# A change to a kernel

A Trainium2 kernel in Tile. Each change is traced through the code before it is run; then its result is given, and at the end why.

## The inputs

From the reference program:

~~~python
kernel_name = 'mk_conv_preact_d2_conv_nchw96_9f5660'
~~~

The reference program's inputs, by name, type and shape:

~~~text
x: float32 [4, 96, 128, 128]
L0_conv_in_w: float32 [192, 96]
L0_conv_in_b: float32 [192]
L0_conv_dw_w: float32 [192, 1, 3, 3]
L0_conv_dw_b: float32 [192]
L0_conv_x_proj_weight: float32 [4, 8, 192]
L0_conv_dt_projs_weight: float32 [4, 192, 6]
L0_conv_dt_projs_bias: float32 [4, 192]
L0_conv_A_logs: float32 [768, 1]
L0_conv_Ds: float32 [768]
L0_conv_ln_w: float32 [192]
L0_conv_ln_b: float32 [192]
L0_conv_out_w: float32 [96, 192]
L0_conv_out_b: float32 [96]
L1_conv_w_conv2: float32 [96, 96, 3, 3]
L1_conv_aw1: float32 [96, 96, 3, 3]
L1_conv_aw2: float32 [96, 96, 3, 3]
L1_conv_aw3: float32 [96, 96, 3, 3]
L1_conv_w_full: float32 [96, 192, 1, 1]
L1_conv_b_full: float32 [96]
L1_conv_sc1: float32 []
L1_conv_sc2: float32 []
L1_conv_res_coef: float32 []
L1_conv_nc1: float32 []
L1_conv_nc2: float32 []
~~~

## The kernel

This version passes the check below. Parts that the changes do not touch are left out, as marked.

~~~python
import math
from contextlib import ExitStack
import concourse.bass as bass
import concourse.tile as tile
from concourse import mybir
from concourse.masks import make_identity
from concourse._compat import with_exitstack
F32 = mybir.dt.float32
BF16 = mybir.dt.bfloat16
AF = mybir.ActivationFunctionType
ALU = mybir.AluOpType
AX = mybir.AxisListType
PSUM = bass.MemoryType.PSUM
DRAM = bass.MemoryType.DRAM
C = 96
H = W = 128
L = H * W
CH = 512
NCH = L // CH
R = CH // W
RANK = 6
NK = 4
# ... lines 23 to 26 left out
PW = W + 1
# ... lines 28 to 38 left out
KI = 60
KS = 2 * KI
SN = 1024
NS = L // SN
RS = SN // W
UW = 16
NU = W // UW
ZR = 8
# ... lines 47 to 49 left out
PARTS = [(0, 0, 0, 0, 128), (0, 128, 1, 0, 64), (1, 0, 1, 64, 64), (1, 64, 2, 0, 128)]
@with_exitstack
def kernel_body(
# ... lines 53 to 60 left out
    dt_wT: bass.AP,
# ... lines 62 to 66 left out
    out_wT: bass.AP,
# ... lines 68 to 77 left out
):
    nc = tc.nc
    NB = x.shape[0]
    const = ctx.enter_context(tc.tile_pool(name="const", bufs=1))
    small = ctx.enter_context(tc.tile_pool(name="small", bufs=2))
    dram = ctx.enter_context(tc.tile_pool(name="dram", bufs=2, space=DRAM))
    def load(src, name):
        t = const.tile(list(src.shape), F32, name=name, tag=name)
        nc.sync.dma_start(t, src)
        return t
    def load_inner(src, name, pool=const):
        t = pool.tile([128, 2] + list(src.shape[2:]), F32, name=name, tag=name)
        for p, j, c0, c1, at in ((0, 0, 0, 96, 0), (96, 1, 0, 32, 0), (0, 1, 32, 96, 1), (64, 1, 32, 96, 1)):
            nc.gpsimd.dma_start(t[p : p + c1 - c0, at], src[c0:c1, j])
        return t
    xpw = const.tile([128, 2, 32], F32, name="xpw", tag="xpw")
    with tc.tile_pool(name="wx", bufs=1) as wx:
        xpi = load_inner(x_projT, "xpi", wx)
        for o in range(2):
            for to, of, n in ((0, 0, 6), (6, 8, 6), (12, 6, 2), (14, 14, 2)):
                nc.vector.tensor_copy(
                    xpw[:, :, 16 * o + to : 16 * o + to + n],
                    xpi[:, :, 32 * o + of : 32 * o + of + n],
                )
    def load_groups(src, name):
        t = const.tile([128, 3, NK], F32, name=name, tag=name)
        for _, ch, g, p, n in HALVES:
            j, c = divmod(ch, C)
            nc.gpsimd.dma_start(t[p : p + n, g], src[c : c + n, :, j])
# ... lines 107 to 110 left out
    lnw = load(ln_w, "lnw")
    lnb = load(ln_b, "lnb")
    outb = load(out_b, "outb")
    bful = load(b_full, "bful")
    gmean = load(group_mean, "gmean")
    scal = const.tile([C, 5], F32, name="scal", tag="scal")
    nc.sync.dma_start(scal, scalars.partition_broadcast(C))
    sc1, sc2, res, nc1, nc2 = (scal[:, i : i + 1] for i in range(5))
    ident = const.tile([C, C], F32, name="ident", tag="ident")
    make_identity(nc, ident)
    pick = const.tile([64, 32], BF16, name="pick", tag="pick")
    for q in range(2):
        at = 32 * q + 16
        nc.vector.tensor_copy(pick[:, q::2], ident[0:64, at : at + 16])
    def filled(value, name, n=C, p=C):
        t = const.tile([p, n], F32, name=name, tag=name)
# ... lines 127 to 130 left out
    mean192 = filled(1.0 / (2 * C), "mean192")
    zeros = filled(0.0, "zeros", PW + 4)
    patches = const.tile([128, 1], F32, name="patches", tag="patches")
    nc.vector.memset(patches, 1.0)
    for p in (W // 3, 2 * (W // 3) + 1):
        nc.sync.dma_start(patches[p : p + 1], zeros[0:1, 0:1])
    signs = const.tile([128, 1], F32, name="signs", tag="signs")
    nc.vector.memset(signs[64:96], 1.0)
    nc.vector.memset(signs[96:128], -1.0)
    eps = const.tile([128, 1], F32, name="eps", tag="eps")
    nc.vector.memset(eps, LN_EPS)
    def col(name, width=1):
        return small.tile([C, width], F32, name=name, tag=name)
    def rsqrt(dst, var):
        t = col("rsq")
        nc.vector.tensor_scalar(t, var, GN_EPS, None, ALU.add)
        nc.scalar.activation(t, t, AF.Sqrt)
        nc.vector.reciprocal(dst, t)
    def combine(ps, stats, mat, name):
        n = stats.shape[0]
        mv = small.tile([n, 2], F32, name=f"mv{n}", tag=f"mv{n}")
        nc.vector.bn_aggr(mv, stats)
        p1 = bank(ps)[:n, 0:2]
        nc.tensor.matmul(p1, lhsT=mat, rhs=mv, start=True, stop=True)
        r = small.tile([n, 2], F32, name=name, tag=name)
        nc.vector.tensor_copy(r, p1)
        d2 = small.tile([n, 1], F32, name=f"d2{n}", tag=f"d2{n}")
        nc.vector.tensor_sub(d2, mv[:, 0:1], r[:, 0:1])
        nc.vector.tensor_mul(d2, d2, d2)
        p2 = bank(ps)[:n, 0:2]
        nc.tensor.matmul(p2[:, 0:1], lhsT=mat, rhs=d2, start=True, stop=True)
        nc.vector.tensor_add(r[:, 1:2], r[:, 1:2], p2[:, 0:1])
        return r, mv
    negA = const.tile([128, 3, NK], F32, name="negA", tag="negA")
    nc.scalar.activation(negA, al, AF.Exp)
    nc.vector.tensor_scalar(negA, negA, -1.0, None, ALU.mult)
    dsum = const.tile([128, 3], F32, name="dsum", tag="dsum")
    nc.vector.tensor_reduce(dsum, dsk, AX.X, ALU.add)
    def split3(pool, src, shape):
        pieces = []
        for i in range(3):
            t = pool.tile(shape, BF16, name=f"piece{i}", tag=f"piece{i}")
            nc.scalar.copy(t, src)
            if i < 2:
# ... lines 175 to 225 stand in the diff
        n = 1
        for d in shape[1:]:
            n *= d
        t = bank(ps)[: shape[0], :n]
        return t if len(shape) == 2 else t.rearrange("p (a b) -> p a b", b=shape[2])
    def co_run(left, right, pace):
        owed = 0.0
        for cost in left:
            owed += cost * pace
            while owed > 0:
                got = next(right, 0)
                if got == 0:
                    return
                if got is None:
                    owed = 0.0
                    break
                owed -= got
    class Later:
        def __init__(self):
            self.queue = []
        def __call__(self, f, chunks=0):
            self.queue.append((chunks, f))
        def tick(self):
            due = [f for k, f in self.queue if k == 0]
            self.queue = [(k - 1, f) for k, f in self.queue if k]
            for f in due:
                f()
        def flush(self):
            while self.queue:
                self.tick()
# ... lines 256 to 258 left out
        before = {}
# ... lines 260 to 276 left out
    def project_weights(pool):
        ws = []
        with tc.tile_pool(name="wq", bufs=1, side="left") as pq:
            for k, parts in enumerate(STACK):
                n = (128, 128, C + KK + 1)[k]
                m = 3 if k < 2 else 1
                w = pool.tile([n, m, 2 * C], F32, name=f"wp{k}")
                raw = pq.tile([n, 2 * C], F32, name=f"raw{k}")
                for p, c0, c1, dh, d in parts:
                    q = p + c1 - c0
                    nc.sync.dma_start(raw[p:q], in_wT[c0:c1])
                    src = dw_wT[3 * dh : 3 * dh + 3] if k < 2 else dw_wT[6 + d : 7 + d]
                    nc.sync.dma_start(w[p:q], src.partition_broadcast(q - p))
                if k == 2:
                    nc.sync.dma_start(raw[C : C + KK], in_b[0].partition_broadcast(KK))
                    nc.sync.dma_start(w[C : C + KK, 0], dw_wT)
                    nc.gpsimd.dma_start(
                        w[n - 1 : n, 0].rearrange("p (j c) -> p j c", j=2),
                        dw_b.rearrange("c j -> j c").unsqueeze(0),
                    )
                    nc.sync.dma_start(
                        raw[n - 1 : n].rearrange("p (j c) -> p j c", j=2),
                        ones[0:1].unsqueeze(1).to_broadcast([1, 2, C]),
                    )
                nc.vector.tensor_scalar(raw, raw, 0.5, None, ALU.mult)
                nc.vector.tensor_mul(w, w, raw.unsqueeze(1).to_broadcast([n, m, 2 * C]))
                ws.append(w)
            one = pq.tile([128, PW], F32, name="one")
            nc.vector.memset(one, 1.0)
            nc.vector.memset(one[:, 0:1], 0.0)
            where = dram.tile([1, (H + 2) * PW + 4], F32, name="where", bufs=1)
            nc.sync.dma_start(where[:, 0:PW], zeros[0:1, 0:PW])
            nc.sync.dma_start(
                where[0, PW : (H + 1) * PW].rearrange("(h w) -> h w", w=PW), one
            )
            nc.sync.dma_start(where[:, (H + 1) * PW :], zeros[0:1])
            taps = dram.tile([KK + 1, H * PW], F32, name="taps", bufs=1)
            for t in range(KK):
                at = (t // 3) * PW + t % 3
                nc.sync.dma_start(taps[t : t + 1], where[:, at : at + H * PW])
            nc.vector.memset(one, 1.0)
            nc.sync.dma_start(taps[KK].rearrange("(h w) -> h w", w=PW), one)
        return ws, taps
    def image_stats(b, pool):
        stats = pool.tile([C, NCH, 6], F32, name=f"stats{b % 2}", tag=f"stats{b % 2}")
        def run(p2, ahead):
            xf = x[b].rearrange("c h w -> c (h w)")
            tiles = []
            for i in range(NCH + ahead - 1):
                if i < NCH:
                    tiles.append(p2.tile([C, CH], F32, name="xst", bufs=ahead))
                    nc.sync.dma_start(tiles[-1], xf[:, bass.ts(i, CH)])
                yield 0.7
                if i >= ahead - 1:
                    nc.vector.bn_stats(stats[:, i - ahead + 1], tiles.pop(0))
                yield 0.7
        return stats, run
    def project(b, weights, stats, beside, zb, xdt, xbc, ps):
        ws, taps = weights
        SP = ZR * PW + 2
        last = H // ZR - 1
        with tc.tile_pool(name="a2", bufs=2, side="left") as p2:
            beside = beside(p2, 1) if beside else iter(())
            later, parts = Later(), {}
            y0s = []
            for i in range(2):
                y = p2.tile([128, SP + 2 * PW], F32, name=f"y0{i}", bufs=1)
                nc.gpsimd.memset(y[0:C], 0.0)
                y0s.append(y)
            def strip_in(s):
# ... lines 347 to 350 left out
                rows = y[0:C, 0 : (ZR + 2) * PW].rearrange("p (h w) -> p h w", w=PW)
# ... lines 352 to 355 left out
            ahead = strip_in(0)
# ... lines 357 to 396 left out
            def tick(cost):
                later.tick()
                for e in by_table[:]:
                    e[0] -= 1
                    if e[0] < 0:
                        by_table.remove(e)
                        e[1]()
                return cost
            def rows_out(z1, z2, s):
# ... lines 406 to 427 left out
                def store():
                    for q in range(2):
                        sl = slice((2 * s + q) * CH, (2 * s + q + 1) * CH)
# ... lines 431 to 440 left out
            def cols_out(rp, s):
# ... lines 442 to 455 left out
                def store():
                    h = (s - HS + 1) * ZR
                    for dst, r, n in ((xdt, 0, 12), (xbc, 12, 4)):
                        for i in range(3):
                            to = dst[1, i].rearrange("r (w h) -> w r h", h=H)
# ... lines 461 to 479 left out
            ys = stacked(0, *ahead)
            later.flush()
            before = None
            for s in range(last + 1):
# ... lines 484 to 486 left out
                for q in range(3):
                    pz = bank(ps)
                    for i, (k, d) in enumerate(terms):
# ... lines 490 to 504 left out
                        if i == 2 and q == 0 and s < last:
                            ahead = strip_in(s + 1)
                        if i == 4:
                            next(beside, None)
                    to = z1[:, :, q * R : (q + 1) * R] if q < 2 else z2
# ... lines 510 to 522 left out
                ys = nxt
# ... lines 524 to 536 left out
        nc.scalar.activation(dst, src, AF.Softplus, bias=bias)
    def ssm_scan(zb, xdt, xbc, yms, ready):
        with (
            tc.tile_pool(name="b1", bufs=1, side="right") as p1,
            tc.tile_pool(name="bps", bufs=1, space=PSUM, side="right") as ps,
        ):
# ... lines 543 to 564 left out
            def rows_in(n):
# ... lines 566 to 568 left out
                sl = slice(lows(n) * SN, (lows(n) + 2) * SN)
                imgs = images(g)
                xr = p1.tile([KS, 2 * SN], BF16, name="xr", bufs=4)
                for a, img in enumerate(imgs):
                    at = a * KI
                    r = k // 2 * RANK
                    src = xdt[img][k % 2, :, r : r + RANK, sl]
# ... lines 576 to 578 left out
                    src = xbc[img][k % 2, :, r : r + 2, sl]
# ... lines 580 to 610 left out
            def deltas(n):
# ... lines 612 to 618 left out
                xr = pairs[n - n % 2]["xr"]
                at = (c - lows(n - n % 2)) * SN
                for half in range(2):
                    pd = ps.tile([128, CH], F32, name="pd", bufs=2)
                    sl = slice(at + half * CH, at + half * CH + CH)
# ... lines 624 to 628 left out
            def softplus_of(n):
# ... lines 630 to 632 left out
                for half in range(2):
                    to = live[n]["dl"][:, bass.ts(half, CH)]
# ... lines 635 to 641 left out
            def spread(n, q, half):
                xr = pairs[n - n % 2]["xr"]
                p = ps.tile([128, CH], F32, name="pBC", bufs=3)
                at = (steps[n][3] - lows(n - n % 2)) * SN + half * CH
                nc.tensor.matmul(
                    p,
                    lhsT=wbc[0 : xr.shape[0], steps[n][0] % 3, q],
                    rhs=xr[:, at : at + CH],
# ... lines 650 to 655 left out
            def times_u(n):
# ... lines 657 to 659 left out
                if first:
                    sl = y[:, bass.ts(c, SN)]
                    nc.scalar.activation(
                        as_u(n, sl), u_view(n), AF.Copy, scale=dsum[:, g % 3 : g % 3 + 1]
# ... lines 664 to 666 left out
            def times_b(n, half):
                p = live[n]["B", half]
                nc.vector.tensor_mul(p, live[n]["dl"][:, bass.ts(half, CH)], p)
            def scan(n, half):
                _, k, i = steps[n][:3]
                h, p = live[n]["dA"][:, bass.ts(half, CH)], live[n]["B", half]
                back = k >= 2
                at = 0 if back else CH - 1
                if half != halves(n)[0]:
                    o = (1 - half) * CH + at
                    init = live[n]["dA"][:, o : o + 1]
                elif i:
                    o = 0 if back else SN - 1
# ... lines 680 to 682 left out
                if back:
                    h, p = h[:, ::-1], p[:, ::-1]
                nc.vector.tensor_tensor_scan(h, h, p, init, ALU.mult, ALU.add)
            def times_c(n, half):
                sl = bass.ts(half, CH)
                nc.vector.tensor_mul(
                    live[n]["dl"][:, sl], live[n]["dA"][:, sl], live[n]["C", half]
                )
            def into_y(n):
                g, k, _, c, _, last = steps[n]
                v = yviews[k % 2][:, c * RS : (c + 1) * RS]
                t = live[n]["dl"]
                nc.gpsimd.tensor_add(
                    v, v, t.rearrange("p (a b) -> p a b", b=W)
                )
                if last:
                    stores.append((channels(yms, g)[:, bass.ts(c, SN)], y[:, bass.ts(c, SN)]))
                live.pop(n - 2, None)
            def store():
                while stores:
                    nc.sync.dma_start(*stores.pop())
            def there(n):
                g, k, _, c = steps[n][:4]
                return all(ready.get(i, 0) > (c if k == 0 else NS - 1) for i in images(g))
# ... lines 707 to 724 left out
            for n in range(total):
                while not there(min(n + 8, total - 1)):
                    yield None
                one, two = halves(n)
                spread(n, 1, one)
                spread(n, 0, two)
                times_b(n, one)
                scan(n, one)
                times_c(n, one)
# ... lines 734 to 740 left out
                if n % 2 == 0:
                    while by_table:
                        by_table.pop(0)[1]()
                spread(n, 1, two)
                if n + 1 < total:
                    spread(n + 1, 0, halves(n + 1)[0])
                deltas(n + 4)
                times_b(n, two)
                scan(n, two)
                times_c(n, two)
                store()
                if n:
                    into_y(n - 1)
                if n % 2 == 0:
                    rows_in(n + 6)
                yield 2.6
            store()
            into_y(total - 1)
            store()
    def ssm_output(b, yms, xnew, stats, ps, side):
# ... lines 761 to 783 stand in the diff
                                pm[32 * g : 32 * g + 32],
                                lhsT=mean192[:, 0:32],
                                rhs=(y, sq)[g % 2][:, j, bass.ts(g // 2, CH)],
# ... lines 787 to 846 stand in the diff
        a = col("rstd1")
        rsqrt(a, gs[:, 1:2])
        m = col("m1")
        nc.vector.tensor_sub(m, mv[:, 0:1], gs[:, 0:1])
        nc.vector.tensor_mul(m, m, a)
        pt = bank(ps)[:C, 0:1]
        nc.tensor.matmul(pt, lhsT=mean96, rhs=m, start=True, stop=True)
        shift0 = col("b1")
        nc.vector.scalar_tensor_tensor(shift0, gs[:, 0:1], a, pt, ALU.mult, ALU.add)
        nc.vector.tensor_scalar(shift0, shift0, -1.0, None, ALU.mult)
        nc.vector.memset(cnt, 0.0)
        nc.vector.scalar_tensor_tensor(
            cnt[:, 3, 0:1], mv[:, 0:1], a, shift0, ALU.mult, ALU.add
        )
        t = col("t1")
        nc.vector.tensor_mul(t, a, a)
        nc.vector.tensor_mul(t, t, mv[:, 1:2])
        nc.vector.scalar_tensor_tensor(
            cnt[:, 4, 0:1], cnt[:, 3, 0:1], cnt[:, 3, 0:1], t, ALU.mult, ALU.add
        )
        nc.vector.tensor_scalar(cnt[:, 3:5, 0], cnt[:, 3:5, 0], float(L), None, ALU.mult)
        with tc.tile_pool(name="n2", bufs=2, side=side) as p2:
            def piece(t):
                y = p2.tile([C, SN], F32, name="xn")
                nc.sync.dma_start(y, xnew[:, bass.ts(t, SN)])
                return y
            later = Later()
            ahead = piece(0)
            for i in range(NS):
# ... lines 876 to 891 stand in the diff
            pt = bank(ps)[:C, 0:5]
            nc.tensor.matmul(pt, lhsT=ones, rhs=c5, start=True, stop=True)
            g5 = col("g5", 5)
            nc.vector.tensor_copy(g5, pt)
            num, s1, s2 = col("num", 2), col("s1", 2), col("s2", 2)
            for d, at, of in ((num, 0, None), (s1, 1, 3), (s2, 2, 4)):
                nc.vector.tensor_copy(d[:, 0:1], g5[:, at : at + 1])
                if of is None:
                    nc.vector.tensor_scalar(
                        d[:, 1:2], g5[:, 0:1], -1.0, TOTAL, ALU.mult, ALU.add
                    )
                else:
                    nc.vector.tensor_sub(d[:, 1:2], g5[:, of : of + 1], g5[:, at : at + 1])
            inv = col("inv", 2)
            nc.vector.reciprocal(inv, num)
            avg, navg = col("avg", 2), col("navg", 2)
            nc.vector.tensor_mul(avg, s1, inv)
            nc.vector.tensor_scalar(navg, avg, -1.0, None, ALU.mult)
            var = col("var", 2)
            nc.vector.tensor_mul(var, s1, avg)
            nc.vector.tensor_sub(var, s2, var)
            nc.vector.tensor_scalar(var, var, 1.0 / TOTAL, 0.0, ALU.mult, ALU.max)
            sa = col("a", 2)
            rsqrt2 = col("rsqrt2", 2)
            nc.vector.tensor_scalar(rsqrt2, var, LN_EPS, None, ALU.add)
            nc.scalar.activation(rsqrt2, rsqrt2, AF.Sqrt)
            nc.vector.reciprocal(rsqrt2, rsqrt2)
            nc.vector.tensor_scalar(sa, num, 1.0 / TOTAL, None, ALU.mult)
            nc.scalar.activation(sa, sa, AF.Sqrt)
# ... lines 921 to 923 left out
            scale = col("scale", 2)
            nc.vector.tensor_add(scale, sa, scal[:, 0:2])
            rs, rh, half = col("rs", 2), col("rh", 2), col("half", 2)
            nc.vector.tensor_scalar(half, scal[:, 3:5], 0.5, None, ALU.mult)
            nc.vector.tensor_mul(rs, half, sa)
            nc.vector.tensor_mul(rh, half, shift)
            nc.vector.tensor_scalar(rs, rs, res, None, ALU.add)
# ... lines 931 to 934 left out
            nc.vector.reciprocal(ia, a)
            nc.vector.tensor_add(low[:, 0:1], rs[:, 1:2], ia)
            nc.vector.tensor_add(low[:, 1:2], rh[:, 1:2], bful)
            nc.vector.tensor_mul(ia, ia, shift0)
            nc.vector.tensor_sub(low[:, 1:2], low[:, 1:2], ia)
            keep.update(up=up, low=low, a=a, b=shift0, scale=scale, shift=shift)
            ahead = piece(0)
            for i in range(NS):
                y = ahead
                if i + 1 < NS:
                    ahead = piece(i + 1)
                nc.scalar.activation(y, y, AF.Identity, scale=a, bias=shift0)
                v = y.rearrange("p (h w) -> p h w", w=W)
                for side_, m in ((0, x1d), (1, x2d)):
                    h = p2.tile([C, RS, PW], F32, name=f"half{side_}")
                    nc.gpsimd.memset(h[:, :, 0:1], 0.0)
                    to = h[:, :, 1:PW]
                    nc.scalar.activation(
                        to, v, AF.Identity,
                        scale=scale[:, side_ : side_ + 1], bias=shift[:, side_ : side_ + 1],
                    )
                    op = ALU.is_le if side_ else ALU.is_gt
                    later(lambda to=to, v=v, op=op: nc.vector.scalar_tensor_tensor(
                        to, v, 0.0, to, op, ALU.mult
                    ))
                    at = (i * RS + 1) * PW
                    later(lambda m=m, at=at, h=h: nc.sync.dma_start(
                        m[:, at : at + RS * PW], h.rearrange("p h w -> p (h w)")
                    ), 1)
                later.tick()
                yield 3.5
            later.flush()
    def new_map(name):
        m = dram.tile([C, (H + 2) * PW + 4], F32, name=name, tag=name, bufs=1)
        nc.sync.dma_start(m[:, 0:PW], zeros[:, 0:PW])
        nc.sync.dma_start(m[:, (H + 1) * PW :], zeros[:, 0 : PW + 4])
        return m
    def products_weights(wt, v, s):
        nc.vector.tensor_copy(wt[:, :, 0:2], v[:, :, 0:3:2])
        nc.vector.tensor_add(s, v[:, :, 0], v[:, :, 2])
        nc.vector.tensor_scalar(s, s, 0.5, None, ALU.mult)
        for i, sign in ((2, 0.5), (3, -0.5)):
            nc.vector.scalar_tensor_tensor(wt[:, :, i], v[:, :, 1], sign, s, ALU.mult, ALU.add)
    def pair_weights():
        four, nine = [], []
        with tc.tile_pool(name="wq", bufs=1, side="left") as pw:
            for i, pair in enumerate(((aw1, aw3), (aw2, w_conv2))):
                g = pw.tile([C, 3, 3, 2, C], F32, name="g")
                for j, src in enumerate(pair):
                    v = src.rearrange("c (h w) o -> c h w o", w=3)
# ... lines 985 to 987 left out
                wt = pw.tile([C, 3, 4, 2 * C], F32, name="wt")
                s = pw.tile([C, 3, 2 * C], F32, name="s")
                products_weights(wt, g, s)
                for made, t in ((four, wt), (nine, g)):
                    wd = dram.tile(
# ... lines 993 to 997 left out
    def stacked_weights(pool, wd, name):
# ... lines 999 to 1001 left out
        w3 = pool.tile([32 * k, n], F32, name=f"{name}3", tag=f"{name}3")
# ... lines 1003 to 1006 left out
        for i in range(k):
            nc.sync.dma_start(w3[32 * i : 32 * i + 32], wd[64:96, 2, i])
# ... lines 1009 to 1011 left out
        tiles = [pool.tile([128, CR * PW + 4], F32, name=f"y{i}", tag=f"y{i}") for i in range(3)]
# ... lines 1013 to 1016 left out
        at = (r0 + 2) * PW
# ... lines 1018 to 1024 left out
        def of(t, k, p0=0, p1=128):
# ... lines 1026 to 1046 left out
    def products(ps, jobs, ws, later):
        w1, w2, w3 = ws
# ... lines 1049 to 1103 left out
    class Taps:
# ... lines 1105 to 1112 left out
        def flat(self, m):
            return self.rings[m].rearrange("p r i w -> p (r i w)")
        def rows(self, m, r0, r, c0):
            i = r0 // 3 % self.slots
            v = self.rings[m][:, 0 : min(3, r), i : i + (r + 2) // 3, c0:PW]
            return v.rearrange("p r i w -> p i r w")
# ... lines 1119 to 1137 left out
        def multiplied(self, g, ks, kept):
# ... lines 1139 to 1148 left out
            sl = self.sm.rearrange("p t o -> p (t o)")[:, k0 * C : k1 * C]
# ... lines 1150 to 1173 left out
        def weights(self, watd):
# ... lines 1175 to 1178 left out
            flat = self.sm.rearrange("p t o -> p (t o)")
# ... lines 1180 to 1198 left out
    def first_32(img, m, v, c0, r, k):
        r0, r = r
        def f():
            if m:
                for i in range(v.shape[1]):
                    nc.vector.bn_stats(img.c2a[96:128, k + i], v[96:128, i])
                to = img.c2d[0:32, r0 * W : (r0 + r) * W]
            else:
                to = img.vd[0:32, (r0 + 1) * PW : (r0 + 1 + r) * PW]
            to = to.rearrange("c (h w) -> c h w", h=r)
# ... lines 1209 to 1211 left out
    def other_64(img, m, t, parts, chunks, k):
        def f():
# ... lines 1214 to 1217 left out
            for q, (r0, r) in enumerate(chunks):
                if m:
                    to = img.c2d[32:96, r0 * W : (r0 + r) * W]
                else:
                    to = img.vd[32:96, (r0 + 1) * PW : (r0 + 1 + r) * PW]
                nc.sync.dma_start(to, t[64 * q : 64 * q + 64, : to.shape[1]])
        return f
    def pair_sets(img, taps, later, pool, rows, inputs, convolve):
# ... lines 1226 to 1229 left out
        for s, chunks in enumerate(strips_of(rows)):
            for m in (0, 1):
                read = []
                for q, (r0, r) in enumerate(chunks):
# ... lines 1234 to 1236 left out
                    to = [(0, 128, taps.rows(m, r0, r, 1), r)]
# ... lines 1238 to 1249 left out
                if rs == [rows, rows]:
                    to = [(0, 128, by_threes(v, rows), rows)]
                else:
                    to = [
# ... lines 1254 to 1260 left out
    def attention(img, ps):
        with (
            tc.tile_pool(name="d1", bufs=1, side="left") as p1,
            tc.tile_pool(name="d2", bufs=2, side="left") as p2,
            tc.tile_pool(name="d3", bufs=3, side="left") as p3,
        ):
# ... lines 1267 to 1273 left out
            def load(c):
                if c < len(todo):
                    m, rows = todo[c]
# ... lines 1277 to 1302 left out
            for c in range(len(todo) - 2 * len(strips), len(todo)):
# ... lines 1304 to 1306 left out
                to = by_threes(oc.rearrange("p (h w) -> p h w", w=W), r)
                def out(oc=oc, to=to, r0=r0, r=r, k=k):
                    for i in range(to.shape[1]):
                        v = oc[:, i * 3 * W : min(i * 3 + 3, r) * W]
                        nc.vector.bn_stats(img.ost[:, k + i], v)
                    nc.sync.dma_start(img.od[:, r0 * W : (r0 + r) * W], oc)
# ... lines 1313 to 1315 left out
    def direct_maps(img, ps):
        img.mapped = True
        with (
            tc.tile_pool(name="g1", bufs=1, side="left") as p1,
            tc.tile_pool(name="g2", bufs=2, side="left") as p2,
            tc.tile_pool(name="g3", bufs=3, side="left") as p3,
# ... lines 1322 to 1361 left out
                def out():
                    for p, e, v, r in to:
                        of = pc[p:e, : r * W].rearrange("p (h w) -> p h w", w=W)
                        nc.scalar.copy(v, by_threes(of, r))
                    later(then)
# ... lines 1367 to 1373 left out
    def attn_output(img, ps, side):
        keep = img.keep
        up, low, scale, shift = (keep[n] for n in ("up", "low", "scale", "shift"))
        ob = out[img.b].rearrange("c h w -> c (h w)")
        with (
            tc.tile_pool(name="f1", bufs=1, side=side) as p1,
            tc.tile_pool(name="f3", bufs=2, side=side) as p3,
        ):
# ... lines 1382 to 1386 left out
            for mv, st, p, e, k in (
                (mva, img.c2a, 96, 128, 4 * n - 1),
                (mvb, img.c2b, 0, 64, 2 * n),
                (mvb, img.c2b, 64, 128, 2 * n - 1),
            ):
                v = st[p:e, :k].rearrange("p c s -> p (c s)")
                nc.vector.bn_aggr(mv[p:e], v)
            halves = ((mva[96:128], m96[96:128]), (mvb, mrows[img.mapped]))
            def over(n):
                pt = bank(ps)[:, 0:n]
# ... lines 1397 to 1411 left out
            nc.vector.tensor_scalar(w1, wful[:, 0], ro, None, ALU.mult)
            w2 = p1.tile([C, C], F32, name="w2")
            nc.vector.tensor_scalar(w2, wful[:, 1], r2, None, ALU.mult)
            pt = bank(ps)[:C, 0:1]
# ... lines 1416 to 1418 left out
            def loads(t):
                got = []
                for name, src in (("o", img.od), ("c2", img.c2d), ("xx", img.xnew)):
                    y = p3.tile([C, SN], F32, name=name)
                    nc.sync.dma_start(y, src[:, bass.ts(t, SN)])
                    got.append(y)
                return got
            ahead = loads(0)
            for t in range(NS):
                o, c2, xx = ahead
                if t + 1 < NS:
                    ahead = loads(t + 1)
                nc.scalar.activation(
                    xx, xx, AF.Identity, scale=keep["a"], bias=keep["b"]
                )
                x1 = p3.tile([C, SN], F32, name="x1")
                nc.scalar.activation(x1, xx, AF.Identity, scale=scale[:, 0:1], bias=shift[:, 0:1])
                nc.vector.scalar_tensor_tensor(x1, xx, 0.0, x1, ALU.is_gt, ALU.mult)
                nc.vector.scalar_tensor_tensor(
                    c2, c2, s2[0:C, 0:1], x1, ALU.subtract, ALU.mult
                )
                e = p3.tile([C, SN], F32, name="e")
                nc.scalar.activation(e, xx, AF.Identity, scale=up[:, 0:1], bias=up[:, 1:2])
                nc.vector.scalar_tensor_tensor(e, xx, 0.0, e, ALU.is_gt, ALU.mult)
                nc.vector.scalar_tensor_tensor(e, xx, low[:, 0:1], e, ALU.mult, ALU.add)
                for h in range(2):
                    sl = bass.ts(h, CH)
                    pf = part(ps, C, CH)
                    nc.tensor.matmul(pf, lhsT=w1, rhs=o[:, sl], start=True, stop=False)
                    nc.tensor.matmul(pf, lhsT=w2, rhs=c2[:, sl], start=False, stop=True)
                    nc.vector.scalar_tensor_tensor(e[:, sl], pf, lb, e[:, sl], ALU.add, ALU.add)
                    yield 2.6
                nc.sync.dma_start(ob[:, bass.ts(t, SN)], e)
    class Image:
        def __init__(self, b):
            self.b = b
            self.xnew, self.c2d, self.od = (
                dram.tile([C, L], F32, name=n) for n in ("xnew", "c2d", "od")
            )
            self.watd = dram.tile([C, 3, 4, C], F32, name="watd")
            self.x1d, self.x2d, self.vd = maps[b % 2]
            n = NSTRIP
            self.stats, self.c2a, self.c2b, self.ost = (
# ... lines 1462 to 1466 left out
            self.cnt = istats[b % 2].tile([C, 5, NS], F32, name="cnt", tag="cnt")
            self.keep = {}
            self.mapped = False
        def norm(self, yms, ps, side):
            yield from ssm_output(self.b, yms, self.xnew, self.stats, ps, side)
            yield from split_norm(
                self.xnew, self.x1d, self.x2d, self.stats, self.keep, self.cnt, ps, side
# ... lines 1474 to 1482 left out
    zb, yms = (
        [dram.tile(shape, F32, name=f"{n}{p}", tag=f"{n}{p}", bufs=1) for p in range(npair)]
        for n, shape in (("zb", [2, 2 * C, NU, H, UW]), ("yms", [2, 2 * C, L]))
    )
    xdt, xbc = (
        [
            dram.tile([2, 3, n, L], BF16, name=f"{m}{b}", tag=f"{m}{b}", bufs=1)
            for b in range(NB)
        ]
        for m, n in (("xdt", 2 * RANK), ("xbc", 4))
    )
    ready = {}
    by_table = []
    def projections(images, weights, stats, wp, ps):
        for b in images:
            beside = None
            if b + 1 < NB:
                stats[b + 1], beside = image_stats(b + 1, wp)
            yield from project(
                b, weights, stats[b], beside, zb[b // 2][b % 2], xdt[b], xbc[b], ps
            )
            ready[b] = H // ZR
    early = ExitStack()
# ... lines 1506 to 1516 stand in the diff
            co_run(left, last, pace)
            drain(left)
    four, nine = pair_weights()
# ... lines 1520 to 1529 stand in the diff
    early.close()
    istats.append(ctx.enter_context(tc.tile_pool(name="istats1", bufs=1, side="left")))
    const = ctx.enter_context(tc.tile_pool(name="const2", bufs=1, side="left"))
    wful = load(w_full, "wful")
    m96 = filled(1.0 / C, "m96", 128, 128)
    mrows = []
    for i, rows in enumerate((CR * NSTRIP, H // 2 + 1)):
        mrows.append(const.tile([128, 128], F32, name=f"mrows{i}", tag=f"mrows{i}"))
        nc.vector.memset(mrows[i][0:64], rows / (H * C))
        nc.vector.memset(mrows[i][64:128], (H - rows) / (H * C))
    psl = ctx.enter_context(tc.tile_pool(name="psa", bufs=6, space=PSUM, side="left"))
    psr = ctx.enter_context(tc.tile_pool(name="psr", bufs=2, space=PSUM, side="right"))
    wp = ctx.enter_context(tc.tile_pool(name="wpairs", bufs=1, side="left"))
    pairs = [stacked_weights(wp, wd, f"wd{i}") for i, wd in enumerate(four)]
    for b in range(NB):
        light = []
        if b:
            light.append(imgs[b - 1].close(psr, "right"))
        if b + 1 < NB:
            imgs[b + 1] = Image(b + 1)
            light.append(imgs[b + 1].norm(yms[(b + 1) // 2][(b + 1) % 2], psr, "right"))
        light = chain(*light)
        left = imgs[b].attend(psl)
        co_run(left, light, 0.5 if b else 1.5)
        drain(left)
        drain(light)
    drain(imgs[NB - 1].close(psr, "right"))
def _laid_out(inputs):
# ... lines 1558 to 1569 left out
    for at, k in ((0, 0), (8, 2), (32, 1), (40, 3)):
# ... lines 1571 to 1573 left out
    d = {
# ... lines 1575 to 1580 left out
        "dt_wT": arr("L0_conv_dt_projs_weight").transpose(2, 0, 1),
        "dt_b": halves(arr("L0_conv_dt_projs_bias")),
        "a_logs": halves(arr("L0_conv_A_logs").reshape(NK, 2 * C)),
        "ds": halves(arr("L0_conv_Ds").reshape(NK, 2 * C)),
        "ln_w": halves(arr("L0_conv_ln_w")),
        "ln_b": halves(arr("L0_conv_ln_b")),
        "out_wT": arr("L0_conv_out_w").T.reshape(2, C, C).transpose(1, 0, 2),
# ... lines 1588 to 1620 left out
~~~

## The check

Each version is built for the chip and then run in the instruction-level simulator with its race detector on. The run must end, and the outputs must be finite and agree with the reference within bounds. A version can fail by a data race, a semaphore race, a deadlock, NaN or inf, wrong values, a read of memory that it has not written, or a refusal by the build. The simulator fills memory that was never written with NaN and refuses most reads of bytes that still belong to an earlier tile. Tile gives a tile its slot at its first write; tiles of one tag take their slots in the order in which the code first writes them, while other ready work may be reordered; a deadlock over slots is found when the kernel is built.

## Change 1, to the kernel above

~~~diff
--- before.py
+++ after.py
@@ -175,51 +175,55 @@
                 nc.vector.tensor_sub(src, src, t)
             pieces.append(t)
         return pieces
-    wdt = const.tile([KS, 3, NK, 128], BF16, name="wdt", tag="wdt")
-    wbc = const.tile([KS, 3, 2, 128], BF16, name="wbc", tag="wbc")
-    with tc.tile_pool(name="w0", bufs=1) as w0:
-        wf = w0.tile([RANK, NK, 2 * C], F32, name="wf")
-        nc.gpsimd.dma_start(wf, dt_wT)
-        one = w0.tile([3, 128], BF16, name="one")
-        nc.vector.memset(one, 1.0)
-        nc.vector.memset(wdt, 0.0)
-        nc.vector.memset(wbc, 0.0)
-        flat = "p k c -> p (k c)"
-        pieces = split3(w0, wf.rearrange(flat), [RANK, NK * 2 * C])
-        for img, ch, g, p, n in PARTS:
-            row = img * KI if g == 1 else 0
-            for w in range(3):
-                src = pieces[w].rearrange("p (k c) -> p k c", k=NK)[:, :, ch : ch + n]
-                for i in range(3):
-                    at = row + w * 18 + i * RANK
-                    nc.gpsimd.dma_start(wdt[at : at + RANK, g, :, p : p + n], src)
-            for q in range(2):
-                at = row + 54 + q
-                nc.gpsimd.dma_start(wbc[at : at + 5 : 2, g, q, p : p + n], one[:, :n])
-    outws = const.tile([C, 2, C], F32, name="outws", tag="outws")
-    outbs = const.tile([C, 1], F32, name="outbs", tag="outbs")
-    with (
-        tc.tile_pool(name="w3", bufs=1) as w3,
-        tc.tile_pool(name="ps0", bufs=1, space=PSUM) as ps0,
-    ):
-        outw = w3.tile([C, 2, C], F32, name="outw")
-        nc.sync.dma_start(outw, out_wT)
-        for j in range(2):
-            nc.vector.tensor_scalar(
-                outws[:, j], outw[:, j], lnw[:, j : j + 1], None, ALU.mult
-            )
-        pb = ps0.tile([C, 1], F32, name="pb")
-        for j in range(2):
-            nc.tensor.matmul(
-                pb, lhsT=outw[:, j], rhs=lnb[:, j : j + 1], start=(j == 0), stop=(j == 1)
-            )
-        nc.vector.tensor_add(outbs, pb, outb)
-        pw = ps0.tile([C, C], F32, name="pw")
-        for j in range(2):
-            nc.tensor.matmul(
-                pw, lhsT=mean192, rhs=outws[:, j], start=(j == 0), stop=(j == 1)
-            )
-        nc.vector.tensor_sub(outws, outws, pw.unsqueeze(1).to_broadcast([C, 2, C]))
+    def scan_weights():
+        wdt = const.tile([KS, 3, NK, 128], BF16, name="wdt", tag="wdt")
+        wbc = const.tile([KS, 3, 2, 128], BF16, name="wbc", tag="wbc")
+        with tc.tile_pool(name="w0", bufs=1) as w0:
+            wf = w0.tile([RANK, NK, 2 * C], F32, name="wf")
+            nc.gpsimd.dma_start(wf, dt_wT)
+            one = w0.tile([3, 128], BF16, name="one")
+            nc.vector.memset(one, 1.0)
+            nc.vector.memset(wdt, 0.0)
+            nc.vector.memset(wbc, 0.0)
+            flat = "p k c -> p (k c)"
+            pieces = split3(w0, wf.rearrange(flat), [RANK, NK * 2 * C])
+            for img, ch, g, p, n in PARTS:
+                row = img * KI if g == 1 else 0
+                for w in range(3):
+                    src = pieces[w].rearrange("p (k c) -> p k c", k=NK)[:, :, ch : ch + n]
+                    for i in range(3):
+                        at = row + w * 18 + i * RANK
+                        nc.gpsimd.dma_start(wdt[at : at + RANK, g, :, p : p + n], src)
+                for q in range(2):
+                    at = row + 54 + q
+                    nc.gpsimd.dma_start(wbc[at : at + 5 : 2, g, q, p : p + n], one[:, :n])
+        return wdt, wbc
+    def output_weights():
+        outws = const.tile([C, 2, C], F32, name="outws", tag="outws")
+        outbs = const.tile([C, 1], F32, name="outbs", tag="outbs")
+        with (
+            tc.tile_pool(name="w3", bufs=1) as w3,
+            tc.tile_pool(name="ps0", bufs=1, space=PSUM) as ps0,
+        ):
+            outw = w3.tile([C, 2, C], F32, name="outw")
+            nc.sync.dma_start(outw, out_wT)
+            for j in range(2):
+                nc.vector.tensor_scalar(
+                    outws[:, j], outw[:, j], lnw[:, j : j + 1], None, ALU.mult
+                )
+            pb = ps0.tile([C, 1], F32, name="pb")
+            for j in range(2):
+                nc.tensor.matmul(
+                    pb, lhsT=outw[:, j], rhs=lnb[:, j : j + 1], start=(j == 0), stop=(j == 1)
+                )
+            nc.vector.tensor_add(outbs, pb, outb)
+            pw = ps0.tile([C, C], F32, name="pw")
+            for j in range(2):
+                nc.tensor.matmul(
+                    pw, lhsT=mean192, rhs=outws[:, j], start=(j == 0), stop=(j == 1)
+                )
+            nc.vector.tensor_sub(outws, outws, pw.unsqueeze(1).to_broadcast([C, 2, C]))
+        return outws, outbs
     def bank(ps):
         return ps.tile([128, CH], F32, name="bank", tag="bank")
     def part(ps, *shape):
@@ -761,23 +765,21 @@
         with tc.tile_pool(name="c2", bufs=2, side=side) as p2:
             xb = x[b].rearrange("c h w -> c (h w)")
             ym = yms.rearrange("(j p) l -> p j l", j=2)
+            rd = dram.tile([L], F32, name="rd")
             later = Later()
+            ys, near = {}, {}
             def load_y(c):
-                y = p2.tile([C, 2, SN], F32, name="y")
-                nc.sync.dma_start(y, ym[:, :, bass.ts(c, SN)])
-                return y
-            mq = [p2.tile([128, H], F32, name=f"mq{i}", bufs=1) for i in range(2)]
-            ahead = load_y(0)
-            for c in range(NS):
-                y = ahead
-                if c + 1 < NS:
-                    ahead = load_y(c + 1)
-                sq = p2.tile([C, 2, SN], F32, name="rx")
-                nc.scalar.activation(sq, y, AF.Square)
-                later.tick()
-                yield 1.0
-                def sums(c=c, y=y, sq=sq):
-                    pm = bank(ps)
+                if c < NS:
+                    ys[c] = p2.tile([C, 2, SN], F32, name="y", bufs=3)
+                    nc.sync.dma_start(ys[c], ym[:, :, bass.ts(c, SN)])
+            def deviations(c):
+                y = ys[c]
+                sq = p2.tile([C, 2, SN], F32, name="sq", bufs=1)
+                st = p2.tile([128, CH], F32, name="st", bufs=1)
+                mq = p2.tile([RS, 2, W], F32, name="mq")
+                m, q = mq[:, 0], mq[:, 1]
+                pm = bank(ps)
+                def sums():
                     for j in range(2):
                         for g in range(4):
                             nc.tensor.matmul(
@@ -787,60 +789,67 @@
                                 start=(j == 0),
                                 stop=(j == 1),
                             )
-                    st = p2.tile([128, CH], F32, name="st")
-                    n = SN // W
-                    def out():
-                        for i in range(2):
-                            nc.sync.dma_start(
-                                mq[i][n * c : n * c + n], st[32 * i : 32 * i + 65 : 64]
+                    later(lambda: nc.scalar.copy(st, pm))
+                    later(rows, 1)
+                def rows():
+                    for i in range(2):
+                        nc.sync.dma_start(mq[:, i], st[32 * i : 32 * i + 65 : 64])
+                    later(inverse, 1)
+                def inverse():
+                    nc.vector.tensor_mul(m, m, m)
+                    nc.vector.tensor_sub(q, q, m)
+                    nc.vector.tensor_scalar(q, q, 0.0, None, ALU.max)
+                    nc.scalar.activation(q, q, AF.Sqrt, bias=eps[0:RS])
+                    nc.vector.reciprocal(q, q)
+                    later(back)
+                def back():
+                    to = rd[bass.ts(c, SN)]
+                    nc.sync.dma_start(to.rearrange("(p f) -> p f", f=W), q)
+                    near[c] = p2.tile([C, 2, SN], F32, name="rx")
+                    nc.sync.dma_start(near[c][:, 1], xb[:, bass.ts(c, SN)])
+                    later(lambda: nc.sync.dma_start(near[c][:, 0], to.partition_broadcast(C)))
+                nc.scalar.activation(sq, y, AF.Square)
+                later(sums)
+            load_y(0)
+            load_y(1)
+            yield 2.0
+            for c in range(NS + 1):
+                if c < NS:
+                    deviations(c)
+                later.tick()
+                yield 1.4
+                later.tick()
+                yield 1.4
+                if c:
+                    y = ys.pop(c - 1)
+                    rx = near.pop(c - 1)
+                    t = y[:, 0]
+                for h in range(2):
+                    if c:
+                        po = part(ps, C, CH)
+                        sl = bass.ts(h, CH)
+                        for j in range(2):
+                            nc.tensor.matmul(
+                                po, lhsT=outws[:, j], rhs=y[:, j, sl],
+                                start=(j == 0), stop=(j == 1),
                             )
-                    later(lambda: nc.scalar.copy(st, pm))
-                    later(out, 1)
-                later(sums)
+                        def scaled(t=t, po=po, sl=sl, rx=rx, at=2 * c - 2 + h):
+                            nc.vector.tensor_mul(t[:, sl], po, rx[:, 0, sl])
+                            nc.vector.scalar_tensor_tensor(
+                                t[:, sl], t[:, sl], outbs, rx[:, 1, sl], ALU.add, ALU.add
+                            )
+                            nc.vector.bn_stats(stats[:, at], t[:, sl])
+                        later(scaled)
+                        if h:
+                            to = xnew[:, bass.ts(c - 1, SN)]
+                            later(lambda t=t, to=to: nc.sync.dma_start(to, t), 1)
+                    later.tick()
+                    yield 1.4
                 later.tick()
-                yield 1.0
-            ahead = load_y(0)
-            later.flush()
-            m, q = mq
-            nc.vector.tensor_mul(m, m, m)
-            nc.vector.tensor_sub(q, q, m)
-            nc.vector.tensor_scalar(q, q, 0.0, None, ALU.max)
-            nc.scalar.activation(q, q, AF.Sqrt, bias=eps)
-            nc.vector.reciprocal(q, q)
-            yield 3.0
-            rd = dram.tile([L], F32, name="rd")
-            nc.sync.dma_start(rd.rearrange("(p f) -> p f", f=W), q)
-            def load_r(c):
-                rx = p2.tile([C, 2, SN], F32, name="rx")
-                nc.sync.dma_start(rx[:, 0], rd[bass.ts(c, SN)].partition_broadcast(C))
-                nc.sync.dma_start(rx[:, 1], xb[:, bass.ts(c, SN)])
-                return rx[:, 0], rx[:, 1]
-            near = load_r(0)
-            yield 3.0
-            for c in range(NS):
-                y, (rb, xc) = ahead, near
-                if c + 1 < NS:
-                    ahead, near = load_y(c + 1), load_r(c + 1)
-                t = p2.tile([C, SN], F32, name="xo")
-                for h in range(2):
-                    po = part(ps, C, CH)
-                    sl = bass.ts(h, CH)
-                    for j in range(2):
-                        nc.tensor.matmul(
-                            po, lhsT=outws[:, j], rhs=y[:, j, sl], start=(j == 0), stop=(j == 1)
-                        )
-                    def scaled(t=t, po=po, sl=sl, rb=rb, xc=xc, at=2 * c + h):
-                        nc.vector.tensor_mul(t[:, sl], po, rb[:, sl])
-                        nc.vector.scalar_tensor_tensor(
-                            t[:, sl], t[:, sl], outbs, xc[:, sl], ALU.add, ALU.add
-                        )
-                        nc.vector.bn_stats(stats[:, at], t[:, sl])
-                    later(scaled)
-                    if h:
-                        to = xnew[:, bass.ts(c, SN)]
-                        later(lambda t=t, to=to: nc.sync.dma_start(to, t), 1)
-                    later.tick()
-                    yield 2.3
+                yield 1.4
+                later.tick()
+                load_y(c + 2)
+                yield 1.4
             later.flush()
     def split_norm(xnew, x1d, x2d, stats, keep, cnt, ps, side):
         gs, mv = combine(ps, stats.rearrange("p c s -> p (c s)"), gmean, "gs1")
@@ -876,16 +885,17 @@
                 y = ahead
                 if i + 1 < NS:
                     ahead = piece(i + 1)
+                r = p2.tile([C, SN], F32, name="xr")
+                nc.scalar.activation(
+                    r, y, AF.Relu, scale=a, bias=shift0, accum_out=cnt[:, 1, i : i + 1]
+                )
+                later(lambda y=y, r=r, i=i: nc.vector.tensor_scalar(
+                    y, r, 0.0, None, ALU.is_gt, ALU.add, accum_out=cnt[:, 0, i : i + 1]
+                ))
                 z = p2.tile([C, SN], F32, name="xz")
-                nc.scalar.activation(z, y, AF.Identity, scale=a, bias=shift0)
-                later(lambda y=y, z=z, i=i: nc.vector.tensor_scalar(
-                    y, z, 0.0, None, ALU.is_gt, ALU.add, accum_out=cnt[:, 0, i : i + 1]
-                ))
-                r = p2.tile([C, SN], F32, name="xr")
-                nc.scalar.activation(r, z, AF.Relu, accum_out=cnt[:, 1, i : i + 1])
-                nc.scalar.activation(r, r, AF.Square, accum_out=cnt[:, 2, i : i + 1])
+                nc.scalar.activation(z, r, AF.Square, accum_out=cnt[:, 2, i : i + 1])
                 later.tick()
-                yield 3.5
+                yield 2.4
             later.flush()
             c5 = col("c5", 5)
             nc.vector.tensor_reduce(c5, cnt, AX.X, ALU.add)
@@ -1506,11 +1516,13 @@
     psl = early.enter_context(tc.tile_pool(name="psl", bufs=3, space=PSUM, side="left"))
     last = ssm_scan(zb, xdt, xbc, yms, ready)
     with tc.tile_pool(name="wp", bufs=1, side="left") as wp:
-        weights = project_weights(wp)
         stats = {}
         stats[0], run = image_stats(0, wp)
         with tc.tile_pool(name="a0", bufs=4, side="left") as p2:
             drain(run(p2, 4))
+        weights = project_weights(wp)
+        wdt, wbc = scan_weights()
+        outws, outbs = output_weights()
         first = len(traced())
         for images, pace in (([0], 0.25), ([1], 0.75), ([2, 3], 1.35)):
             left = projections(images, weights, stats, wp, psl)
@@ -1520,10 +1532,10 @@
     istats = [ctx.enter_context(tc.tile_pool(name="istats0", bufs=1, side="left"))]
     imgs = {0: Image(0)}
     left = imgs[0].norm(yms[0][0], psl, "left")
-    co_run(left, last, 1.2)
+    co_run(left, last, 0.25)
     drain(left)
     left = direct_maps(imgs[0], psl)
-    co_run(left, last, 0.75)
+    co_run(left, last, 0.95)
     drain(left)
     drain(last)
     in_order(first)
~~~

### Trace

1. Hunks in order.
 - Hunk 1 wraps the `wdt`/`wbc` and `outws`/`outbs` construction in `scan_weights()` and `output_weights()`, which return them. Pools `w0`, `w3` and `ps0` now open at call time.
 - Hunk 2 rewrites `ssm_output` from two passes to one pipelined pass. Tags: `y` (3 slots), `sq` (1), `st` (1), `mq` ([RS,2,W], 2), `rx` (2); `xo` is gone.
 - Hunk 3 is the unchanged `sums` matmuls plus the rest of that pipeline (`rows`, `inverse`, `back`, `scaled`).
 - Hunk 4, in `split_norm`, takes Relu straight from `y`, counts from `r`, and squares into `xz`.
 - Hunk 5 calls `image_stats` first, then the three weight builders.
 - Hunk 6 changes paces 1.2 to 0.25 and 0.75 to 0.95.

2. Names in hunk 1. Are `wdt`, `wbc`, `outws`, `outbs` bound before use? `ssm_scan` and `ssm_output` read them as free variables of `kernel_body`. `last = ssm_scan(...)` only creates a generator; its body starts at the first `next` inside `co_run`, after `wdt, wbc = scan_weights()`. The norm runs later still. `const` is rebound to `const2` only after `early.close()`, so both builders use the original pool.

3. PSUM at the new place. `psl` holds three banks and `ps0` adds `pb` and `pw`: 5 of 8. `bps` has `pd` 2 and `pBC` 3 in the printed lines and opens only once the scan starts, after the `with` of `ps0` has closed. 3 + 5 = 8 fits as before. `w0` and `w3` nest above `wp` and close first, and `b1` is not open then. `mean192`, `lnw`, `lnb`, `outb` are written above.

4. `later` timing. `tick` runs entries with k == 0 and decrements the rest, then the callbacks append. So `later(f)` runs at the next tick and `later(f, 1)` at the one after. Each trip of c has six ticks: two before the h loop, two within it, two after.
 - T1: `sums(c)` writes `pm`; queues the copy and `rows` (k=1).
 - T2: copy `pm` to `st`.
 - T3: `rows` DMAs into `mq`; queues `inverse` (k=1).
 - T4: `inverse` is decremented. T5: `inverse` runs, queues `back`.
 - T6: `back` writes `rd`, allocates `near[c]`, loads `near[c][:, 1]`, queues the broadcast.
 - T1 of c+1: the broadcast fills `near[c][:, 0]`.

5. Is `near[c-1]` complete when popped? `near.pop(c - 1)` stands after T2 of trip c; its key was set at T6 of trip c-1 and its first half was issued at T1 of trip c. For c=1, `near[0]` exists. For c=16, `near[15]` exists and `deviations` is skipped. The lambda's lookup `near[c][:, 0]` runs at T1, before the pop, so no KeyError. Both halves are written earlier in program order than `scaled` reads them.

6. Does the `y` ring hold? Before the loop, chunks 0 and 1 load. Trip 0 ends with load 2, the third slot. Trip 1: the matmuls of `y0` go before T3 and T4, `scaled` writes `t = y[:, 0]` in place, the store queued with k=1 passes T4 and runs at T5, then `load_y(3)` reuses the slot after T6. Middle trip 8: chunk 7's store at T5, then load 10. Trip 14 asks for 16, refused by `c < NS`. No load is traced before its slot's last reader, so nothing waits forward.

7. Does writing `t` over `y[:, 0]` damage a later operand? `sums(c-1)` ran one trip earlier. Half 0 writes only columns 0 to 511 after both its `po` matmuls; half 1 reads columns 512 to 1023, untouched. `t`, `po`, `sl`, `rx`, `at` are default arguments, so late binding cannot swap them. `at = 2*c-2+h` covers 0 to 31, matching NCH = 32.

8. Single-slot tags. `sq` of c+1 is written in `deviations(c+1)`, after `sums(c)` at T1 of c. `st` of c+1 is copied after `rows(c)` read it. `mq` is first written at T3 and last read at T6, within two slots. `rx` of c appears at T6, after `scaled` of c-1 at T4. All safe.

9. PSUM slots with `psr` at two: first writes go `pm` (T1), `po` h=0 (after T2), `po` h=1 (after T3). `pm` is read at T2 and the first `po` at T3, so two slots suffice, and tile() order equals write order. The four groups of `sums` sit in different quadrants of one bank; the Trainium skill's PSUM page states that groups in different quadrants of a bank are independent, so `start=(j == 0)` clears nobody else's bits.

10. Values and shapes. `st[32*i : 32*i+65 : 64]` gives partitions 0, 64 (means of halves 0, 1) for i=0 and 32, 96 (squares) for i=1: 2x512 elements into `mq[:, i]`, 8x128, in linear order. `q` is clamped, then Sqrt with `eps[0:RS]` and reciprocal. `back` stores 8x128 into 1024 elements of `rd`, and the broadcast returns that slice to all 96 partitions. Chunk c's own statistics suffice, because the norm is per pixel. `rd` is a DRAM tile, so its write-then-read is a tracked dependency and not queue order; the skill's DMA page warns that queue order would not be enough.

11. Operand legality: `tensor_mul(t, po, rx)` has one PSUM input; `mq` inputs start at partition 0; no GpSimd operand is in PSUM.

12. `split_norm`: `r = Relu(a*y + shift0)`, and `r > 0` exactly where the affine value is positive. The deferred `tensor_scalar` overwrites `y` after Relu read it, and `r` is not overwritten by Square because that writes `z`. The `cnt` columns are the same three as before.

13. Pace and `yms`. Could `norm` read chunks of image 0 that the scan has not traced? New loads come every 8.4 units at 0.25, about 2.1 units of scan per chunk, against 2.0 x 1.2 = 2.4 before, so the margins hardly differ. Image 0 needs groups 0 and 1 only, and the scan has run beside four projections by then. The costs of the projections are left out. `drain(last)` still ends the scan.

14. Space of `c2`. Before: `y` 16384, `rx` 16384, `mq` 1024, `st` 4096, `xo` 8192 = 46080. After: 24576 + 8192 + 2048 + 2048 + 16384 = 53248, 7168 bytes more per partition. The co-resident `b1` and attention pools are mostly left out, so the total cannot be formed.

15. Weighing. No fault is found. The riskiest new access is `rx[:, 0]` in `scaled`, closed by the broadcast queued in `back` and run at T1 of the next trip, before `near.pop(c - 1)`. What remains is the unseen SBUF total, and more faintly the pacing against `yms`. The forecast is that the version passes, with a space refusal as the main alternative.

Verdict before the run: it passes the check (chance of passing: 80 in 100).

### Result

The version passed the check.

## Why change 1 passed

A near version deadlocked:

~~~text
DeadlockException: Deadlock detected!
Tile y_13420 (needed by I-13421, InstDMACopy from kernel.py::774) is waiting for a slot of tag 'y' (without tag= or offset=, a tile's tag is its name) of pool 'c2' (bufs=3); all of that tag's slots are held by y_13329, y_13331, y_13369.
If the tiles on a line above must be live at the same time, raise bufs= for their tag or give some of them another tag.
  line 1629, in kernel: with tile.TileContext(nc) as tc:
~~~

From that version to this one:

~~~diff
--- before.py
+++ after.py
@@ -846,8 +846,8 @@
                     later.tick()
                     yield 1.4
-                load_y(c + 2)
                 later.tick()
                 yield 1.4
                 later.tick()
+                load_y(c + 2)
                 yield 1.4
             later.flush()
~~~

The weakest place is the three-slot `y` ring, because `t = y[:, 0]` is written in place and then stored from its own load slot. In trip 1 chunks 0, 1 and 2 hold all three slots, so `load_y(3)` needs chunk 0's slot. The last access to that slot is the store `later(lambda t=t, to=to: nc.sync.dma_start(to, t), 1)`, queued in the half with `h` equal to 1. That half's own tick only decrements it, and the next tick, the first after the h loop, issues it. Here `load_y(c + 2)` stands after one tick more, so the store is traced before the load.

In the near version `load_y(c + 2)` stood before both closing ticks, so the load was traced ahead of the store that frees its slot. The message fits: `y_13420` waits for tag `y` of pool `c2` (bufs=3), held by `y_13329`, `y_13331` and `y_13369`, likely chunks 0, 1 and 2. Both DMAs are issued by `nc.sync`, and `in_order(first)` keeps each engine's instructions in traced order here, so the waiting load likely blocks the store behind it.

The rule comes from the code and the message: where each engine's order is fixed, as `in_order(first)` fixes it here, a ring load must follow, in traced order, the last access to the tile whose slot it takes if that access is issued by the same engine. The near version produced no program, so nothing would reach a chip; the passing version on a chip was not run.

The trace in hindsight. The forecast was right. Step 6 decided it: chunk 0's store runs at T5 of trip 1 and `load_y(3)` follows T6, which is exactly the order the near version lacked. Recounted: six ticks a trip, 46080 and 53248 bytes, 7168 more, 2.1 against 2.4 units. The SBUF total of step 14 and the pacing of step 13 rested on left-out lines; the pass settles both for this build and simulator run. Step 3's bank sum rested on the printed `bps` tags alone.

To carry over. When two passes are merged into a ring whose tile is overwritten in place and stored by a deferred callback, count the ticks to that store and check that the load reusing the slot is traced after it.
